# A change to a kernel

A Trainium2 kernel in Tile. Each change is traced through the code before it is run; then its result is given, and at the end why.

## The inputs

From the reference program:

~~~python
kernel_name = 'mk_audio_tower_d1_tok_aud1d512_c5a754'
~~~

The reference program's inputs, by name, type and shape:

~~~text
x: float32 [64, 80000]
L0_attn_Wk: float32 [512, 32]
L0_attn_bk: float32 [32]
L0_attn_Wq: float32 [512, 32]
L0_attn_bq: float32 [32]
L0_attn_Wv: float32 [512, 512]
L0_attn_bv: float32 [512]
L0_attn_set_weights: float32 [4]
L0_attn_pos_freqs: float32 [8]
L0_attn_Wg: float32 [512, 512]
L0_attn_bg: float32 [512]
L0_attn_pos_weight: float32 [1]
L0_attn_Wo: float32 [512, 512]
L0_attn_bo: float32 [512]
L0_ffn_Wg: float32 [512, 16]
L0_ffn_bg: float32 [16]
L0_ffn_We: float32 [16, 512, 512]
L0_ffn_be: float32 [16, 512]
~~~

## The kernel

This version passes the check below.

~~~python
import math
from contextlib import ExitStack
from itertools import chain
import numpy as np
import concourse.bacc as bacc
import concourse.bass as bass
import concourse.tile as tile
from concourse import mybir
from concourse._compat import with_exitstack
from concourse.bass_utils import run_bass_kernel_spmd
from concourse.masks import make_identity
F32 = mybir.dt.float32
I32 = mybir.dt.int32
AF = mybir.ActivationFunctionType
ALU = mybir.AluOpType
AX = mybir.AxisListType
B, L, D = 64, 157, 512
T_IN = 80000
P = 128
C = D // P
H = D // 2
GB = 4
NG = B // GB
LP = 160
Q = P // GB
NM = LP // Q
TAIL = NM - 1
SLOT = [0, 1, 3, 4, 2]
HT = P // 2
HN = HT + 2 * P
LT = L - Q * TAIL
BLOCK = [1, 2, 3, 0, 4]
SETS, PLANES = 4, 8
F = SETS * PLANES
E = 16
EPS = 1e-5
PI = math.pi
ROUND = 1.5 * 2.0**23
SEES = [(0, 4 * Q), (Q, 4 * Q), (2 * Q, 4 * Q), (0, LP), (2 * Q, 3 * Q)]
START = [sum(hi - lo for lo, hi in SEES[:n]) for n in range(NM)]
NS = sum(hi - lo for lo, hi in SEES)
ORDER = [TAIL, *range(TAIL)]
@with_exitstack
def audio_tower(ctx: ExitStack, tc: tile.TileContext, a, out):
    nc = tc.nc
    ctx.enter_context(tc.manual_schedule())
    pool = lambda name, bufs, **kw: ctx.enter_context(tc.tile_pool(name=name, bufs=bufs, **kw))
    const = pool("const", 1)
    p1 = pool("p1", 1)
    p2 = pool("p2", 2)
    small = pool("small", 8)
    ps_mm = pool("ps_mm", 4, space=bass.MemoryType.PSUM)
    dram = pool("dram", 2, space=bass.MemoryType.DRAM)
    def load(name, shape, src=None):
        t = const.tile(shape, F32, name=name, tag=name)
        nc.sync.dma_start(out=t, in_=a[name] if src is None else src)
        return t
    def psum():
        return ps_mm.tile([P, 2, 512], F32, tag="mm", name="mm")
    def bank():
        return psum()[:, 0, :]
    S = [{} for _ in range(NG)]
    sub = lambda *x: nc.vector.tensor_tensor(*x, ALU.subtract)
    add = lambda *x: nc.vector.tensor_tensor(*x, ALU.add)
    def half(x, m):
        return x[:, :, HN * m : HN * (m + 1)]
    def tile_of(x, n):
        return x[..., P * SLOT[n] : P * (SLOT[n] + 1)]
    def load_half(g, m):
        if g < NG:
            if m == 0:
                S[g]["xT"] = p1.tile([P, C, 2 * HN], F32, tag="xT", name="xT", bufs=2)
            nc.sync.dma_start(out=half(S[g]["xT"], m), in_=a["frames"][g, m])
    def fold_once(g, m, engine=nc.gpsimd):
        if g < NG:
            ft = half(S[g]["xT"], m)
            even = p2.tile([P, 2, HN], F32, tag="even", name="even")
            add(even, ft[:, :2], ft[:, 2:])
            engine.tensor_tensor(ft[:, :2], ft[:, :2], ft[:, 2:], ALU.subtract)
            S[g]["even", m] = even
    def fold_twice(g, m):
        if g < NG:
            ft, even = half(S[g]["xT"], m), S[g].pop(("even", m))
            add(ft[:, 2], even[:, 0], even[:, 1])
            sub(ft[:, 3], even[:, 0], even[:, 1])
            for n in range(2):
                to, by = ft[:, n], ft[:, 1 - n]
                nc.vector.scalar_tensor_tensor(to, by, lift[:, n : n + 1], to, ALU.mult, ALU.add)
    def load_raw(name, n, parts=(slice(None),)):
        t = p1.tile([P, C, n], F32, tag="we", name=name, bufs=GB)
        for of in parts:
            nc.sync.dma_start(out=t[:, of], in_=a[name][:, of])
        return t
    tables = p1.tile([P, 6 + C, P], F32, tag="we", name="tables", bufs=GB)
    nc.sync.dma_start(out=tables[:, :2], in_=a["tables"][:, :2])
    raw_kq = load_raw("wkq", 2 * F)
    nc.sync.dma_start(out=tables[:, 2:6], in_=a["tables"][:, 2:])
    raw_v = load_raw("wv", D, (slice(1, 2), slice(3, 4), slice(0, C, 2)))
    load_half(0, 0)
    nc.sync.dma_start(out=tables[:, 6:], in_=a["table_sums"].partition_broadcast(P))
    dct_e = load("dct_e", [P, 2, P])
    trig_o = load("trig_o", [P, 2, P + 1])
    lift = load("lift", [P, 2])
    load_half(0, 1)
    bv = load("bv", [P, D], a["bv"].partition_broadcast(P))
    raw_g = load_raw("wg", D)
    freqs = load("freqs", [2 * PLANES, 1])
    ptrig = load("ptrig", [2 * PLANES, 3])
    pos = p2.tile([2 * PLANES, LP], F32, tag="u", name="pos")
    nc.sync.dma_start(out=pos, in_=a["pos"])
    posw = load("posw", [P, 1], a["posw"].partition_broadcast(P))
    setw = load("setw", [2 * F, SETS], a["setw"].partition_broadcast(2 * F))
    setsel = load("setsel", [2 * F, SETS])
    hbg = load("hbg", [P, C], a["bg"])
    bkq = load("bkq", [P, 1])
    bo = load("bo", [P, D], a["bo"].partition_broadcast(P))
    hmask = load("hmask", [P, NS])
    load_half(1, 0)
    load_half(1, 1)
    wo = load("wo", [P, C, D])
    rwq = load("rwq", [P, E, C * GB])
    quad = load("quad", [P, GB, E])
    rbg = load("rbg", [P, GB, E], a["rbg"].partition_broadcast(P))
    revexp = load("revexp", [P, GB, E])
    rowbase = load("rowbase", [P, 3])
    wv = const.tile([P, C, D], F32, name="wv", tag="wv")
    wg = const.tile([P, C, D], F32, name="wg", tag="wg")
    wkq = const.tile([P, C, 2 * F], F32, name="wkq", tag="wkq")
    ident = const.tile([P, P], F32, name="ident", tag="ident")
    make_identity(nc, ident)
    mean = const.tile([P, P], F32, name="mean", tag="mean")
    nc.gpsimd.memset(mean, 1.0 / D)
    power = const.tile([P, NM], F32, name="power", tag="power")
    nc.gpsimd.memset(power, -0.5)
    quarter = const.tile([P, 1], F32, name="quarter", tag="quarter")
    nc.gpsimd.memset(quarter, PI / 2)
    def warm(n):
        ps = bank()
        for _ in range(n):
            nc.tensor.matmul(ps[:, :P], ident, ident, start=True, stop=True)
    PARTS = (((0, 1), (1, 3)), ((2, 1), (3, 3)), ((4, 0),), ((5, 2),))
    def through_dct(raw, k, to, start=True, stop=True, of=(0, 1)):
        last = len(PARTS[k]) - 1
        for i, (table, r) in enumerate(PARTS[k]):
            if i in of:
                nc.tensor.matmul(
                    to,
                    tables[:, table],
                    raw[:, r],
                    start=start and i == 0,
                    stop=stop and i == last,
                    skip_group_check=not stop,
                )
    def add_up(raw, n, tag, engine=nc.vector):
        total = p1.tile([P, 2, n], F32, tag=tag, name="total")
        engine.tensor_tensor(total, raw[:, :2], raw[:, 2:], ALU.add)
        engine.tensor_tensor(total[:, 0], total[:, 0], total[:, 1], ALU.add)
        return total[:, 0]
    def less_mean(total, k, to):
        nc.tensor.matmul(to, tables[:, 6 + k], total, start=False, stop=True, skip_group_check=True)
    def means(total, ps):
        nc.tensor.matmul(ps, mean, total, start=True, stop=True)
    def centre(raw, ps, n):
        sub(raw, raw, ps.unsqueeze(1).to_broadcast([P, C, n]))
    def moments(mv, h):
        st = small.tile([P, 6], F32, tag="st", name="st", bufs=4)
        nc.vector.bn_stats(st, h)
        nc.vector.bn_aggr(mv, st)
    def deviation(rstd, var):
        nc.gpsimd.tensor_scalar(rstd, var, EPS, None, ALU.add)
        nc.gpsimd.tensor_tensor(rstd, rstd, power[:, : rstd.shape[-1]], ALU.pow)
    def shifts(mean, rstd):
        shift = small.tile([P, NM], F32, tag="shift", name="shift")[:, : rstd.shape[-1]]
        nc.gpsimd.tensor_tensor(shift, mean, rstd, ALU.mult)
        nc.gpsimd.tensor_scalar(shift, shift, -1.0, None, ALU.mult)
        return shift
    def by_tokens(ps, x, n, w):
        for c in range(C):
            nc.tensor.matmul(ps, tile_of(x[:, c], n), w[:, c, :], start=(c == 0), stop=(c == C - 1))
        return ps
    deviations = [const.tile([P, Q], F32, name=f"dev{k}", tag=f"dev{k}") for k in range(2)]
    for x in deviations:
        nc.gpsimd.memset(x, 0.0)
    def embed(g, n):
        s = S[g]
        if n == 0:
            s["res"] = {}
            s["res2"] = []
        h = psum()
        h, odd = h[:, 0, :], h[:, 1, :].rearrange("p (n j) -> p n j", n=2)
        by_r = h.rearrange("p (j r) -> p r j", r=4)
        ft = tile_of(s["xT"], n)
        for i in range(2):
            nc.tensor.matmul(by_r[:, 2 * i, :], ft[:, 2 + i], dct_e[:, i, :], start=True, stop=True)
        for i in range(2):
            nc.tensor.matmul(odd[:, i, : P + 1], ft[:, i], trig_o[:, i, :], start=True, stop=True)
        s["h", n] = h, odd
    def residual(g, n):
        s = S[g]
        if n == TAIL:
            return p1.tile([P, D], F32, tag="res_t", name="res_t", bufs=3)
        if n % 2 == 0:
            s["res2"].append(p1.tile([P, 2, D], F32, tag="res", name="res", bufs=6))
        return s["res2"][-1][:, n % 2, :]
    def embed_statistics(g, n):
        s = S[g]
        if n == 0:
            s["mv"] = small.tile([P, NM, 2], F32, tag="mv", name="mv", bufs=2)
        h, odd = s.pop(("h", n))
        s["res"][n] = r = residual(g, n)
        of_r, to_r = (x.rearrange("p (j r) -> p r j", r=4) for x in (h, r))
        sines = p2.tile([P, P + 1], F32, tag="sines", name="sines")
        nc.scalar.copy(sines, odd[:, 1, : P + 1])
        nc.scalar.copy(to_r[:, 0::2, :], of_r[:, 0::2, :])
        add(to_r[:, 1, :], odd[:, 0, :P], sines[:, :P])
        sub(to_r[:, 3, :], odd[:, 0, 1 : P + 1], sines[:, 1 : P + 1])
        moments(s["mv"][:, SLOT[n], :], r)
    def embed_deviation(g, n):
        s = S[g]
        k = slice(SLOT[n], SLOT[n] + 1)
        s["rstd", n] = rstd = deviations[g % 2][:, k]
        deviation(rstd, s["mv"][:, k, 1])
    def embed_deviations(g, of=range(NM), known=False):
        s = S[g]
        lo, hi = min(SLOT[n] for n in of), max(SLOT[n] for n in of) + 1
        rstd, mv = deviations[g % 2][:, lo:hi], s["mv"][:, lo:hi]
        if not known:
            deviation(rstd, mv[:, :, 1])
        shift = shifts(mv[:, :, 0], rstd)
        more = small.tile([P, NM], F32, tag="more", name="more", bufs=6)[:, : hi - lo]
        nc.gpsimd.tensor_scalar(more, rstd, 1.0, None, ALU.add)
        for n in of:
            k = slice(SLOT[n] - lo, SLOT[n] - lo + 1)
            s["rstd", n] = rstd[:, k]
            s["st", n] = shift[:, k], more[:, k]
    def embed_res(g, n):
        s = S[g]
        shift, more = s.pop(("st", n))
        nc.scalar.activation(s["res"][n], s["res"][n], AF.Identity, bias=shift, scale=more)
    def add_bo(g, n):
        r = S[g]["res"][n]
        nc.gpsimd.tensor_tensor(r, r, bo, ALU.add)
    def keep_deviations(g):
        turned = p2.tile([P, Q], F32, tag="turned", name="turned")
        nc.vector.transpose(turned, deviations[g % 2])
        S[g]["row"] = row = dram.tile([NM, GB, Q], F32, tag="row", name="row")
        for i in range(GB):
            nc.sync.dma_start(out=row[:, i], in_=turned[Q * i : Q * i + NM])
    def spread_deviations(g):
        s = S[g]
        s["scale"] = scale = p2.tile([P, 2, HN], F32, tag="even", name="scale")
        row = s.pop("row").rearrange("s b t -> (s b t)")
        nc.sync.dma_start(out=scale.rearrange("p m t -> p (m t)"), in_=row.partition_broadcast(P))
    def scale_all(g):
        s = S[g]
        if g == 0:
            scale = psum()
            lo = 0
            for n in (0, 1, TAIL, TAIL, 2, 3):
                rows = slice(0, P) if n != TAIL else slice(0, HT) if lo < HN - 1 else slice(HT, P)
                m, at = divmod(lo, HN)
                w = rows.stop - rows.start
                nc.tensor.transpose(
                    scale[:, m, at : at + w], s["rstd", n][rows].to_broadcast([w, P]), ident[rows, rows]
                )
                lo += w
        else:
            scale = s.pop("scale")
        for m in range(2):
            x = half(s["xT"], m)
            nc.vector.tensor_tensor(x, x, scale[:, m, :HN].unsqueeze(1).to_broadcast([P, C, HN]), ALU.mult)
    def quarters(w):
        return [[w[:, 2 * k : 2 * k + 2, n * H : (n + 1) * H] for n in range(2)] for k in range(2)]
    def weight_sums(w, t, engine=nc.vector):
        (b11, b12), (b21, b22) = quarters(w)
        less = lambda *x: engine.tensor_tensor(*x, ALU.subtract)
        less(t[0], b12, b11)
        yield
        less(t[1], b22, t[0])
        yield
        less(t[3], b21, t[1])
        yield
        less(t[2], b22, b12)
        yield
    def factors(w, t):
        (b11, b12), (b21, b22) = quarters(w)
        return {1: b11, 2: b21, 3: b22, 4: t[3], 5: t[0], 6: t[1], 7: t[2]}
    def halves(x):
        return [[half(x, m)[:, 2 * k : 2 * k + 2] for k in range(2)] for m in range(2)]
    def alike(first, second):
        n = 2 * P
        yield first[:, :, :n], second[:, :, -n:]
        if first.shape[2] > n:
            yield first[:, :, n:], second[:, :, :-n]
    def token_sums(g, tail=True, engine=nc.vector):
        n = HN if tail else 2 * P
        blocks = S[g]["blocks"]
        (a11, a12), (a21, a22) = [[y[:, :, :n] for y in blocks[0]], [y[:, :, -n:] for y in blocks[1]]]
        S[g]["sums"] = made = {}
        def new(i):
            made[i] = p1.tile([P, 2, HN], F32, tag=f"sum{i}", name="sum")[:, :, :n]
            return made[i]
        for (to, x), (_, y) in zip(alike(new(0), a21), alike(made[0], a22)):
            engine.tensor_tensor(to, x, y, ALU.add)
        yield
        for (x, y), (_, to) in zip(alike(a11, a21), alike(a11, new(2))):
            engine.tensor_tensor(to, x, y, ALU.subtract)
        yield
        sub(new(1), made[0], a11)
        yield
        sub(new(3), a12, made[1])
        yield
    def operand(g, i):
        (a11, a12), (a21, a22) = S[g]["blocks"]
        return {1: a11, 2: a12, 4: a22}[i] if i in (1, 2, 4) else S[g]["sums"][{3: 3, 5: 0, 6: 1, 7: 2}[i]]
    ONTO = {2: 1, 4: 7, 3: 5}
    def room(g, i):
        held = S[g].setdefault("held", {})
        first = i not in ONTO
        ps = psum() if first else held.pop(ONTO[i])
        if i in ONTO.values():
            held[i] = ps
        return ps, first
    def product(g, i, fac):
        ps, first = room(g, i)
        ps = ps[:, :, :H]
        x, w = operand(g, i), fac[i]
        lhs = x[:, :, -2 * P :] if i in (4, 7) else x[:, :, : 2 * P]
        for b in range(2):
            for c in range(2):
                nc.tensor.matmul(
                    ps[:, b, :],
                    lhs[:, c, P * b : P * (b + 1)],
                    w[:, c, :],
                    start=(first and c == 0),
                    stop=(c == 1),
                    skip_group_check=not first,
                )
        return ps
    def gather(i, ps, c):
        (c11, c12), (c21, c22) = c
        if i == 1:
            nc.scalar.copy(c12, ps)
        elif i == 2:
            nc.scalar.copy(c11, ps)
        elif i in (4, 7):
            for (x, y), (_, to) in zip(alike(c12, ps), alike(c12, c21 if i == 4 else c22)):
                add(to, x, y)
        elif i == 5:
            for x, to in alike(ps, c22):
                add(to, x, to)
        else:
            add(c12, ps, c12)
    def value_buffer(g, n):
        s = S[g]
        if n == TAIL:
            s["v", n] = p1.tile([P, D], F32, tag="v_t", name="v_t")
        else:
            s["v2", n // 2] = v = p1.tile([P, 2, D], F32, tag="v", name="v", bufs=2)
            for b in range(2):
                s["v", n + b] = v[:, b, :]
    def value(g, n):
        s = S[g]
        s["vps", n] = by_tokens(psum()[:, 0, :], s["xT"], n, wv)
    def keep_value(g, n):
        s = S[g]
        if n % 2 == 0:
            value_buffer(g, n)
        ps = s.pop(("vps", n))
        if g == 0:
            nc.vector.scalar_tensor_tensor(s["v", n], ps, s["rstd", n], bv, ALU.mult, ALU.add)
        else:
            add(s["v", n], ps, bv)
    def value_product(g, i):
        S[g]["ps"] = i, product(g, i, fac_v)
    def keep_product(g):
        s = S[g]
        i, ps = s.pop("ps")
        if i == 1:
            value_buffer(g, 0)
            value_buffer(g, 2)
        gather(i, ps, [[s["v2", m][:, :, n : n + H] for n in (0, H)] for m in range(2)])
    def add_bv(g, m, of=slice(0, D)):
        v = S[g]["v2", m][:, :, of]
        by = bv[:, of].unsqueeze(1).to_broadcast([P, 2, of.stop - of.start])
        nc.gpsimd.tensor_tensor(v, v, by, ALU.add)
    sigp = const.tile([P, 1], F32, name="sigp", tag="sigp")
    sigp2 = const.tile([P, 1], F32, name="sigp2", tag="sigp2")
    wvec = const.tile([2 * F, 1], F32, name="wvec", tag="wvec")
    pf = const.tile([2 * PLANES, NM, Q], F32, name="pf", tag="pf")
    kf = const.tile([P, NM, GB, Q], F32, name="kf", tag="kf")
    qf = const.tile([P, NM, GB, Q], F32, name="qf", tag="qf")
    att = const.tile([P, 2, NS], F32, name="att", tag="att")
    share = const.tile([P, NS], F32, name="share", tag="share")
    def constants():
        nc.vector.tensor_scalar(hbg, hbg, 0.5, None, ALU.mult)
        sw = lambda name, n: small.tile([2 * F, n], F32, tag=name, name=name, bufs=1)
        mx, ex, sm, rs, pk = sw("sw1", 1), sw("sw2", SETS), sw("sw3", 1), sw("sw4", 1), sw("sw5", 1)
        nc.vector.tensor_reduce(mx, setw, AX.X, ALU.max)
        nc.vector.tensor_scalar(ex, setw, mx, None, ALU.subtract)
        nc.scalar.activation(ex, ex, AF.Exp)
        nc.scalar.activation(sigp, posw, AF.Tanh, scale=0.5)
        turns = p2.tile([2 * PLANES, LP], F32, tag="even", name="turns")
        nc.vector.tensor_scalar(turns, pos, freqs, None, ALU.mult)
        for _ in range(2):
            whole = p2.tile([2 * PLANES, LP], F32, tag="be", name="whole", bufs=1)
            nc.vector.tensor_scalar(whole, turns, ROUND, ROUND, ALU.add, ALU.subtract)
            rest = p2.tile([2 * PLANES, LP], F32, tag="even", name="rest")
            nc.vector.tensor_tensor(rest, turns, whole, ALU.subtract)
            turns = rest
        folded = p2.tile([2 * PLANES, LP], F32, tag="be", name="folded", bufs=1)
        nc.vector.scalar_tensor_tensor(folded, turns, ptrig[:, 0:1], turns, ALU.mult, ALU.max)
        nc.scalar.activation(pf, folded.rearrange("p (s t) -> p s t", t=Q), AF.Sin, bias=ptrig[:, 2:3], scale=ptrig[:, 1:2])
        nc.gpsimd.memset(kf[2 * F :], 0.0)
        nc.gpsimd.memset(qf[2 * F :], 0.0)
        yield
        nc.vector.tensor_reduce(sm, ex, AX.X, ALU.add)
        nc.vector.reciprocal(rs, sm)
        nc.vector.tensor_tensor(ex, ex, setsel, ALU.mult)
        nc.vector.tensor_reduce(pk, ex, AX.X, ALU.add)
        nc.vector.tensor_tensor(wvec, pk, rs, ALU.mult)
        nc.vector.tensor_scalar(sigp2, sigp, 1.0, None, ALU.add)
        nc.vector.tensor_scalar(sigp, sigp, 0.5, 0.5, ALU.mult, ALU.add)
        yield
        ps = bank()
        for n in range(NM):
            lo, hi = SEES[n]
            for i in range(GB):
                to = ps[Q * i : Q * (i + 1), START[n] : START[n] + hi - lo]
                nc.tensor.matmul(to, pf[:, SLOT[n]], pf[:, lo // Q : hi // Q], start=True, stop=True)
        nc.vector.scalar_tensor_tensor(share, ps[:, :NS], sigp2, hmask, ALU.mult, ALU.mult)
        yield
        rows = slice(2 * F, 2 * F + 2 * PLANES)
        for i in range(GB):
            nc.gpsimd.tensor_copy(kf[rows, :, i], pf)
            nc.vector.tensor_scalar(qf[rows, :, i], pf, sigp[: 2 * PLANES], -1.0, ALU.mult, ALU.mult)
        yield
    all_v = t_v = const.tile([P, 4, 2, H], F32, name="t_v", tag="t_v")
    t_o = const.tile([P, 4, 2, H], F32, name="t_o", tag="t_o")
    t_g = const.tile([P, 3, 2, H], F32, name="t_g", tag="t_g")
    t_g = [t_g[:, 0], t_g[:, 1], quarters(wg)[0][1], t_g[:, 2]]
    t_v, t_o = ([x[:, i] for i in range(4)] for x in (t_v, t_o))
    fac_v, fac_g, fac_o = factors(wv, t_v), factors(wg, t_g), factors(wo, t_o)
    def by_halves(ps):
        return ps[:, :, :HN]
    def project(g):
        s = S[g]
        ps = psum()[:, 0, :]
        for c in range(C):
            for k in range(2):
                nc.tensor.matmul(
                    ps[2 * F * k : 2 * F * (k + 1), :HN],
                    wkq[:, c, :],
                    half(s["xT"], k)[:, c],
                    start=(c == 0),
                    stop=(c == C - 1),
                )
        s["u"] = u = p2.tile([P, 2, HN], F32, tag="even", name="u")
        nc.scalar.activation(u[:, 0], ps[:, :HN], AF.Tanh, bias=bkq)
    def fold_phases(g):
        u = S[g]["u"]
        nc.vector.scalar_tensor_tensor(u[:, 1], u[:, 0], -1.0, u[:, 0], ALU.mult, ALU.max)
    def phasors(g, of=(0, 1)):
        u = S[g]["u"]
        for n, to in ((0, kf), (1, qf)):
            if n not in of:
                continue
            for k in range(2):
                rows = slice(2 * F * k + F * n, 2 * F * k + F * (n + 1))
                to_k = to.rearrange("p s b t -> p (s b t)")[:, HN * k : HN * (k + 1)]
                nc.scalar.activation(to_k[F : 2 * F], u[rows, 0], AF.Sin, scale=PI)
                nc.scalar.activation(to_k[:F], u[rows, 1], AF.Sin, bias=quarter[rows], scale=-PI)
    def weigh():
        nc.vector.tensor_scalar(qf[: 2 * F], qf[: 2 * F], wvec, None, ALU.mult)
    def gate_part(g, o):
        s = S[g]
        if o == 0:
            s["gT"] = p1.tile([P, C, 2 * HN], F32, tag="gT", name="gT")
        ps = psum()
        for k in range(2):
            for c in range(C):
                nc.tensor.matmul(
                    ps[:, k, :HN],
                    wg[:, c, o * P : (o + 1) * P],
                    half(s["xT"], k)[:, c],
                    start=(c == 0),
                    stop=(c == C - 1),
                )
        to = s["gT"][:, o].rearrange("p (m t) -> p m t", m=2)
        nc.scalar.activation(to, by_halves(ps), AF.Tanh, bias=hbg[:, o : o + 1], scale=0.5)
    def gate_product(g, i):
        s = S[g]
        if i == 1:
            s["gT"] = p1.tile([P, C, 2 * HN], F32, tag="gT", name="gT")
        (ps, first), rhs, w = room(g, i), operand(g, i), fac_g[i]
        for o in range(2):
            for c in range(2):
                nc.tensor.matmul(
                    ps[:, o, :HN],
                    w[:, c, o * P : (o + 1) * P],
                    rhs[:, c],
                    start=(first and c == 0),
                    stop=(c == 1),
                    skip_group_check=not first,
                )
        part = halves(s["gT"])
        if i != 2:
            gather(i, by_halves(ps), part)
        for k, m, n in ((2, 0, 0), (5, 1, 1), (3, 0, 1), (4, 1, 0)):
            if k == i:
                for o in range(2):
                    to = part[m][n][:, o]
                    c = 2 * n + o
                    of = ps[:, o, :HN] if i == 2 else to
                    nc.scalar.activation(to, of, AF.Tanh, bias=hbg[:, c : c + 1], scale=0.5)
    def scores(g):
        ps = bank()
        for n in range(NM):
            lo, hi = SEES[n]
            for i in range(GB):
                to = ps[Q * i : Q * (i + 1), START[n] : START[n] + hi - lo]
                nc.tensor.matmul(to, kf[:, SLOT[n], i], qf[:, lo // Q : hi // Q, i], start=True, stop=True)
        nc.vector.tensor_tensor(att[:, 0], ps[:, :NS], hmask, ALU.mult)
        nc.vector.tensor_tensor(att[:, 1], att[:, 0], share, ALU.add)
    def read(g, c):
        s = S[g]
        parts = [psum(), psum()]
        banks = [ps[:, b, : 2 * LP] for ps in parts for b in range(2)]
        for n in (3, 0, 1, 2, TAIL):
            for i in range(GB):
                q = slice(Q * i, Q * (i + 1))
                lo, hi = SEES[n]
                to = banks[i].rearrange("p (s t) -> p s t", s=2)[:, :, lo:hi]
                by = att[q, :, START[n] : START[n] + hi - lo]
                nc.tensor.matmul(
                    to, s["v", n][q, c * P : (c + 1) * P], by, start=(n == 3), stop=(n == TAIL)
                )
        for k, ps in enumerate(parts):
            of = slice(2 * k, 2 * k + 2)
            r = ps[:, :, : 2 * LP].rearrange("p b (s n t) -> p b s n t", s=2, n=NM)
            th = s["gT"][:, c].rearrange("p (n b t) -> p b n t", n=NM, b=GB)[:, of]
            for n, op in enumerate((ALU.mult, ALU.add)):
                nc.vector.tensor_tensor(th, r[:, :, n], th, op)
    def output_product(g, i):
        s = S[g]
        ps = product(g, i, fac_o)
        (r11, r12), (r21, r22) = ([r[:, :, n : n + H] for n in (0, H)] for r in s["res2"])
        last = g + 1 == NG
        more = lambda to, x: add(to, to, x)
        if i == 1:
            s["u"] = [p2.tile([P, 2, H], F32, tag="u", name="u") for _ in range(2)]
            nc.scalar.copy(s["u"][0], ps)
        first, second = s["u"]
        if i == 2:
            add(r11, ps, r11)
            if last:
                add_bias(g - 1, ORDER[0])
        elif i == 6:
            add(first, ps, first)
            more(r12, first)
            more(r21, first)
        elif i == 7:
            add(second, ps, first)
            more(r22, second)
        elif i == 5:
            add(r22, ps, r22)
        elif i == 3:
            add(r12, ps, r12)
        elif i == 4:
            add(r21, ps, r21)
            for of in ((2,), (3,)) if last else ((2, 3),):
                statistics2(g, of)
    def output_tail(g):
        s = S[g]
        r = s["res"][TAIL]
        add(r, by_tokens(psum()[:, 0, :], s["gT"], TAIL, wo), r)
    def statistics2(g, of):
        s = S[g]
        mv = small.tile([P, 2, 2], F32, tag="mv2", name="mv2", bufs=3)[:, : len(of)]
        for k, n in enumerate(of):
            moments(mv[:, k, :], s["res"][n])
        rstd = small.tile([P, 2], F32, tag="rstd", name="rstd", bufs=5)[:, : len(of)]
        deviation(rstd, mv[:, :, 1])
        shift = mv[:, :, 0] if at_end(g, of[0]) else shifts(mv[:, :, 0], rstd)
        for k, n in enumerate(of):
            s["st2", n] = rstd[:, k : k + 1], shift[:, k : k + 1]
    def at_end(g, n):
        return g + 1 == NG and n in (3, 0, 1)
    def normal2(g, n):
        s = S[g]
        if n == TAIL:
            x = p1.tile([P, D], F32, tag="v_t", name="x2_t")
        else:
            if n % 2 == 0:
                s["x22"] = p1.tile([P, 2, D], F32, tag="v", name="x2", bufs=2)
            x = s["x22"][:, n % 2, :]
        rstd, shift = s.pop(("st2", n))
        if at_end(g, n):
            nc.vector.tensor_scalar(x, s["res"][n], shift, rstd, ALU.subtract, ALU.mult)
        else:
            nc.scalar.activation(x, s["res"][n], AF.Identity, bias=shift, scale=rstd)
        s["x2", n] = x
    def turn_blocks(g, n):
        s = S[g]
        if n == TAIL:
            s["blocks2"] = p1.tile([P, C * GB, LP], F32, tag="gT", name="turned2")
        to = s["blocks2"].rearrange("p (q c) t -> p c q t", c=C)[..., Q * n : Q * (n + 1)]
        nc.vector.transpose(to, s.pop(("x2", n)).rearrange("p (c q t) -> p c q t", c=C, q=GB))
    def move_blocks(g):
        s = S[g]
        x = p1.tile([P, GB, C, LP], F32, tag="x2T", name="x2T")
        of = s["blocks2"].rearrange("p (q c) t -> p q c t", c=C)
        moves = [(b, q) for b in range(GB) for q in range(GB)]
        for k, (b, q) in enumerate(moves):
            if k == 10:
                yield
            queue = nc.sync if k < 10 else nc.gpsimd
            queue.dma_start(out=x[Q * q : Q * (q + 1), b], in_=of[Q * b : Q * (b + 1), q])
        s["x2T"] = x.rearrange("p b c t -> p c b t")
        yield
    def turn_x2(g, n, copy=nc.scalar.copy):
        s = S[g]
        if n == TAIL:
            x = p1.tile([P, C, 2 * HN], F32, tag="xT", name="x2T_last", bufs=2)
            s["x2T"] = x.rearrange("p c (b t) -> p c b t", b=GB)
        x, tr = s.pop(("x2", n)), bank()
        for c in range(C):
            nc.tensor.transpose(tr[:, c * P : (c + 1) * P], x[:, c * P : (c + 1) * P], ident)
        copy(s["x2T"][:, :, :, Q * n : Q * (n + 1)], tr.rearrange("p (c b t) -> p c b t", c=C, b=GB))
    def xsum(g, lo, hi):
        total = p2.tile([P, C * GB], F32, tag="xsum", name="xsum")
        nc.vector.tensor_reduce(total, S[g]["blocks2"][:, :, lo:hi], AX.X, ALU.add)
        return total
    def route(g):
        s = S[g]
        s["early"] = xsum(g, 0, 2 * Q)
    def route_own(g):
        s = S[g]
        late, total = s.pop("late"), s.pop("early")
        add(total, total, late)
        part = p2.tile([P, E, C * GB], F32, tag="u", name="part")
        nc.vector.tensor_tensor(part, rwq, total.unsqueeze(1).to_broadcast([P, E, C * GB]), ALU.mult)
        each = p2.tile([P, E], F32, tag="each", name="each")
        nc.vector.tensor_reduce(each, part, AX.X, ALU.add)
        own = p2.tile([P, GB, E], F32, tag="own", name="own")
        nc.vector.tensor_tensor(own, quad, each.unsqueeze(1).to_broadcast([P, GB, E]), ALU.mult)
        s["own"] = own.rearrange("p b e -> p (b e)")
    def route_all(g):
        s = S[g]
        ps = bank()[:, : GB * E]
        nc.tensor.matmul(ps, mean, s.pop("own"), start=True, stop=True)
        s["all"] = ps.rearrange("p (b e) -> p b e", b=GB), D / L
    def route_tokens(g):
        s = S[g]
        s["each"] = ps = bank()[:, :L]
        rwg = s.pop("rwg")
        for c in range(C):
            for b in range(GB):
                nc.tensor.matmul(
                    ps[Q * b : Q * (b + 1), :], rwg[:, c, :], s["x2T"][:, c, b, :L], start=(c == 0), stop=(c == C - 1)
                )
    def route_sum(g):
        s = S[g]
        s["tot"] = tot = p2.tile([P, 1], F32, tag="tot", name="tot")
        nc.vector.tensor_reduce(tot, s.pop("each"), AX.X, ALU.add)
    def route_spread(g):
        s = S[g]
        ps = bank()[:, :P]
        nc.tensor.matmul(ps, s.pop("tot").to_broadcast([P, P]), ident, start=True, stop=True)
        s["all"] = ps.rearrange("p (b e) -> p b e", b=GB)[:, :, :E], 1.0 / L
    t = lambda name, shape, dt=F32: p2.tile(shape, dt, tag=name, name=name)
    wide = [P, GB, E]
    over = lambda x: x.unsqueeze(2).to_broadcast(wide)
    def pick(g):
        s = S[g]
        lg, scale = s.pop("all")
        s["logit"] = logit = t("logit", wide)
        nc.vector.scalar_tensor_tensor(logit, lg, scale, rbg, ALU.mult, ALU.add)
        s["top"] = top = t("top", [P, GB])
        nc.vector.tensor_reduce(top, logit, AX.X, ALU.max)
        score = t("score", wide)
        nc.vector.tensor_tensor(score, logit, over(top), ALU.is_equal)
        nc.vector.tensor_tensor(score, score, revexp, ALU.mult)
        s["rev"] = rev = t("rev", [P, GB])
        nc.vector.tensor_reduce(rev, score, AX.X, ALU.max)
    def fetch(g, rooms=(), parts=1, between=lambda: None):
        s = S[g]
        ws = [
            rooms[b] if b < len(rooms) else p1.tile([P, C * D], F32, tag="we", name="we", bufs=GB) for b in range(GB)
        ]
        n = C * D // parts
        of = a["we"].rearrange("r (k n) -> (r k) n", k=parts)
        for k in range(parts):
            rows = t("rows", [P, GB], I32)
            base = rowbase[:, parts + k - 1 : parts + k]
            nc.vector.tensor_scalar(rows, s["rev"], float(-P * parts), base, ALU.mult, ALU.add)
            if k:
                between()
            for b in range(GB):
                nc.gpsimd.indirect_dma_start(
                    out=ws[b][:, n * k : n * (k + 1)],
                    out_offset=None,
                    in_=of,
                    in_offset=bass.IndirectOffsetOnAxis(ap=rows[:, b : b + 1], axis=0),
                )
        s["ws"] = [w.rearrange("p (c o) -> p c o", c=C) for w in ws]
    def pick_gate(g):
        s = S[g]
        logit, top, rev = (s.pop(k) for k in ("logit", "top", "rev"))
        nc.vector.tensor_tensor(logit, logit, over(top), ALU.subtract)
        nc.scalar.activation(logit, logit, AF.Exp)
        expf = t("expf", [P, 1])
        for i in range(GB):
            q = slice(Q * i, Q * (i + 1))
            nc.vector.tensor_scalar(expf[q], rev[q, i : i + 1], -1.0, float(E), ALU.mult, ALU.add)
        s["expi"] = expi = t("expi", [P, 1], I32)
        nc.vector.tensor_copy(expi, expf)
        den = t("den", [P, 1])
        for i in range(GB):
            q = slice(Q * i, Q * (i + 1))
            nc.vector.tensor_reduce(den[q], logit[q, i], AX.X, ALU.add)
        s["gate"] = gate = t("gate", [P, 1])
        nc.vector.reciprocal(gate, den)
    def bias(g):
        s = S[g]
        s["be"] = be = p2.tile([P, D], F32, tag="be", name="be", bufs=1)
        nc.gpsimd.indirect_dma_start(
            out=be,
            out_offset=None,
            in_=a["be"],
            in_offset=bass.IndirectOffsetOnAxis(ap=s["expi"], axis=0),
        )
    def add_bias(g, n):
        s = S[g]
        nc.vector.scalar_tensor_tensor(s["res"][n], s["be"], s["gate"], s["res"][n], ALU.mult, ALU.add)
    def expert_chunk(g, n, c, ps):
        s = S[g]
        for i in range(GB):
            nc.tensor.matmul(
                ps[Q * i : Q * (i + 1), :],
                s["x2T"][:, c, i, Q * n : Q * (n + 1)],
                s["ws"][i][:, c, :],
                start=(c == 0),
                stop=(c == C - 1),
            )
    def expert_out(g, n, ps):
        s = S[g]
        o, at = s["res"][n], Q * BLOCK[n]
        nc.vector.scalar_tensor_tensor(o, ps, s["gate"], o, ALU.mult, ALU.add)
        for i in range(GB):
            for lo, hi in ((0, Q),) if n < TAIL else ((0, Q // 2), (Q // 2, LT)):
                queue = nc.sync if g + 1 < NG or i % 2 == 0 else nc.scalar
                if g + 2 == NG and n in ORDER[1:4]:
                    queue = nc.gpsimd
                queue.dma_start(out=out[GB * g + i, at + lo : at + hi, :], in_=o[Q * i + lo : Q * i + hi, :])
    def expert(g, n, between=lambda c: None):
        ps = psum()
        for c in range(C):
            between(c)
            expert_chunk(g, n, c, ps[:, 0, :])
        between(C)
        expert_out(g, n, ps[:, 0, :])
    def first_values():
        consts = constants()
        warm(8)
        new_kq = bank()[:, : C * 2 * F].rearrange("p (c n) -> p c n", c=C)
        for k in range(C):
            through_dct(raw_kq, k, new_kq[:, k], start=k == 0, stop=False)
        total_kq = add_up(raw_kq, 2 * F, "sum2")
        made = [psum(), psum()]
        of = [ps[:, b, :] for ps in made for b in range(2)]
        for i in range(2):
            for k in range(2):
                through_dct(raw_v, k, of[k], stop=False, of=(i,))
        total = add_up(raw_v, D, "x2T")
        total_g = add_up(raw_g, D, "gT", nc.gpsimd)
        for k in range(2, C):
            through_dct(raw_v, k, of[k], stop=False)
        for m in range(2):
            fold_once(0, m, nc.vector)
            fold_twice(0, m)
        for k in range(C):
            less_mean(total, k, of[k])
            if k % 2:
                nc.scalar.copy(wv[:, k - 1 : k + 1], made[k // 2])
        for k in range(C):
            less_mean(total_kq, k, new_kq[:, k])
        nc.scalar.copy(wkq, new_kq)
        embed(0, 0)
        embed(0, 1)
        embed_statistics(0, 0)
        embed_deviation(0, 0)
        embed_statistics(0, 1)
        embed_deviation(0, 1)
        value(0, 0)
        value(0, 1)
        keep_value(0, 0)
        embed(0, 2)
        embed(0, 3)
        keep_value(0, 1)
        embed_statistics(0, 2)
        embed_deviation(0, 2)
        embed_statistics(0, 3)
        embed_deviation(0, 3)
        next(consts)
        fold_once(1, 0)
        value(0, 2)
        embed(0, TAIL)
        embed_statistics(0, TAIL)
        embed_deviation(0, TAIL)
        embed_deviations(0, known=True)
        keep_value(0, 2)
        value(0, 3)
        mean_g = bank()
        means(total_g, mean_g)
        centre(raw_g, mean_g, D)
        fold_twice(1, 0)
        for n in range(NM):
            embed_res(0, n)
        value(0, TAIL)
        keep_value(0, 3)
        keep_value(0, TAIL)
        scale_all(0)
        next(consts)
        made = [psum(), psum()]
        for k in range(C):
            through_dct(raw_g, k, made[k // 2][:, k % 2])
        nc.scalar.copy(wg[:, :2], made[0])
        fold_once(1, 1)
        embed(1, 0)
        project(0)
        nc.scalar.copy(wg[:, 2:], made[1])
        fold_phases(0)
        embed_statistics(1, 0)
        embed(1, 1)
        next(consts)
        phasors(0, (0,))
        next(consts)
        embed_statistics(1, 1)
        phasors(0, (1,))
    def first_gate():
        made = chain(weight_sums(wv, t_v), weight_sums(wo, t_o))
        def weights():
            next(made)
            next(made)
        gate_part(0, 0)
        weigh()
        fold_twice(1, 1)
        add_bo(0, 0)
        gate_part(0, 1)
        weights()
        scores(0)
        embed(1, 2)
        embed_statistics(1, 2)
        for n in (1, 2, 3, TAIL):
            add_bo(0, n)
        weights()
        weights()
        gate_part(0, 2)
        for n in (3, TAIL):
            embed(1, n)
            embed_statistics(1, n)
        embed_deviations(1)
        keep_deviations(1)
        spread_deviations(1)
        weights()
        gate_part(0, 3)
        for n in range(NM):
            embed_res(1, n)
        load_half(2, 0)
        load_half(2, 1)
    def project_and_values(g):
        project(g)
        made = S[g].pop("made")
        turn_blocks(g - 1, TAIL)
        turn_blocks(g - 1, 2)
        fold_phases(g)
        turn_blocks(g - 1, 3)
        value_product(g, 1)
        keep_product(g)
        normal2(g - 1, 0)
        normal2(g - 1, 1)
        value(g, TAIL)
        next(made)
        if g == 1:
            for n in (2, 3, TAIL):
                add_bo(g, n)
        turn_blocks(g - 1, 0)
        keep_value(g, TAIL)
        turn_blocks(g - 1, 1)
        moves = move_blocks(g - 1)
        next(moves)
        S[g - 1]["late"] = xsum(g - 1, 2 * Q, L)
        value_product(g, 2)
        keep_product(g)
        add_bv(g, 0, slice(0, H))
        next(moves)
        phasors(g)
        value_product(g, 6)
        keep_product(g)
        route(g - 1)
        value_product(g, 7)
        keep_product(g)
        route_own(g - 1)
        value_product(g, 5)
        keep_product(g)
        next(made)
        fold_once(g + 1, 0)
        value_product(g, 4)
        keep_product(g)
        route_all(g - 1)
        pick(g - 1)
        fetch(g - 1)
        value_product(g, 3)
        keep_product(g)
        weigh()
        fold_twice(g + 1, 0)
    def gate(g):
        ahead = g + 1 < NG
        for i in (1, 6, 2, 7, 5, 4, 3):
            gate_product(g, i)
            if i == 1:
                pick_gate(g - 1)
                bias(g - 1)
                fold_once(g + 1, 1)
                add_bv(g, 0, slice(H, D))
                add_bv(g, 1)
            if i == 5 and not ahead:
                scores(g)
            if i == 5:
                fold_twice(g + 1, 1)
            for n in {6: (0,), 2: (1,), 3: (2, 3, TAIL)}.get(i, ()) if ahead else ():
                embed(g + 1, n)
                embed_statistics(g + 1, n)
    def experts_and_embedding(g):
        new = g + 1
        scores(g)
        embed_deviations(new)
        add_bias(g - 1, TAIL)
        add_bias(g - 1, 0)
        expert(g - 1, TAIL)
        load_half(g + 2, 0)
        load_half(g + 2, 1)
        for n in (1, 2, 3):
            add_bias(g - 1, n)
        for n in range(NM):
            embed_res(new, n)
        expert(g - 1, 0)
        keep_deviations(new)
        expert(g - 1, 1)
        spread_deviations(new)
    def attention(g):
        ahead = g + 1 < NG
        if ahead and g > 0:
            for n in range(NM):
                add_bo(g + 1, n)
        if g == 0:
            for _ in weight_sums(wg, t_g, nc.gpsimd):
                pass
        for c in range(C):
            read(g, c)
            if c == 1 and ahead and g > 0:
                expert(g - 1, 2)
                expert(g - 1, 3)
        S[g]["blocks"] = halves(S[g]["gT"])
        made = token_sums(g, tail=False)
        if g == 0:
            for n in (0, 1):
                add_bo(1, n)
        for i in (1, 2, 6, 7, 5, 4, 3):
            output_product(g, i)
            if i == 1:
                for _ in range(4):
                    next(made)
                if ahead:
                    scale_all(g + 1)
                output_tail(g)
                statistics2(g, (TAIL,))
            elif i == 6:
                normal2(g, TAIL)
            elif i == 5 and ahead:
                S[g + 1]["blocks"] = halves(S[g + 1]["xT"])
                S[g + 1]["made"] = later = token_sums(g + 1, engine=nc.gpsimd)
                next(later)
                next(later)
        for of in ((0, 1),) if ahead else ((0,), (1,)):
            statistics2(g, of)
        normal2(g, 2)
        normal2(g, 3)
        if not ahead:
            normal2(g, 0)
    for g in range(NG):
        if g == 0:
            first_values()
            first_gate()
        else:
            project_and_values(g)
            gate(g)
            if g + 1 < NG:
                experts_and_embedding(g)
            else:
                S[g]["rwg"] = rwg = p2.tile([P, C, Q], F32, tag="sines", name="rwg")
                nc.sync.dma_start(out=rwg, in_=a["rwg"])
        attention(g)
    g = NG - 1
    expert(g - 1, ORDER[0])
    normal2(g, 1)
    turn_x2(g, TAIL)
    turn_x2(g, 2)
    turn_x2(g, 3, nc.vector.tensor_copy)
    turn_x2(g, 0)
    turn_x2(g, 1, nc.vector.tensor_copy)
    spare = p1.tile([P, C, 2 * HN], F32, tag="xT", name="spare", bufs=2)
    flat = [x.rearrange("p c o -> p (c o)") for x in (wv, wg, spare)]
    flat[2] = flat[2][:, : C * D]
    def biases():
        pick_gate(g)
        bias(g)
    def routes(c):
        if c == 1:
            route_tokens(g)
            route_sum(g)
        elif c == 2:
            route_spread(g)
            pick(g)
            fetch(g, [*flat, all_v.rearrange("p i c o -> p (i c o)")], 2, biases)
    add_bias(g - 1, ORDER[1])
    expert(g - 1, ORDER[1], routes)
    add_bias(g - 1, ORDER[2])
    expert(g - 1, ORDER[2])
    for n in (3, 4):
        add_bias(g - 1, ORDER[n])
        expert(g - 1, ORDER[n])
    last = psum()
    banks = [last[:, 0, :], *(bank() for _ in range(3)), last[:, 1, :]]
    order = [TAIL, *range(TAIL)]
    for c in range(2):
        for n, ps in zip(order, banks):
            expert_chunk(g, n, c, ps)
    for n in order:
        add_bias(g, n)
    for n, ps in zip(order, banks):
        for c in range(2, C):
            expert_chunk(g, n, c, ps)
        expert_out(g, n, ps)
def _constants():
    k = np.arange(D)[:, None].astype(np.float64)
    t = np.arange(D)[None, :].astype(np.float64)
    dct = np.cos(np.pi * (2.0 * t + 1.0) * k / (2.0 * D))
    scale = np.full((D, 1), np.sqrt(2.0 / D))
    scale[0, 0] = np.sqrt(1.0 / D)
    dct = (scale * dct).astype(np.float32)
    ahead = slice(0, P)
    angle = np.pi * (2.0 * np.arange(P)[:, None] + 1.0) / (2.0 * D)
    j = np.arange(P + 1)[None, :]
    cosines = np.sqrt(2.0 / D) * np.cos(angle) * np.where(j < P, np.cos(4 * j * angle), 0.0)
    sines = np.sqrt(2.0 / D) / np.cos(angle) * np.sin(4 * j * angle)
    tables = [cosines[:, :P].T, cosines[:, 1:].T, sines[:, :P].T, -sines[:, 1:].T, dct[0::4, ahead], dct[2::4, ahead]]
    def trig(half, n, turn):
        rows = np.array([[-1.0, -turn, PI / 2]] * half + [[1.0, turn, 0.0]] * half)
        return np.tile(rows, (n, 1)).astype(np.float32)
    at = np.concatenate([np.arange(Q * BLOCK[n], Q * (BLOCK[n] + 1)) for n in np.argsort(SLOT)])
    norm = 1.0 / np.sqrt(np.float64(PLANES) * (at + 1))
    causal = (np.arange(LP)[:, None] <= at[None, :]) * norm[None, :] * (at < L)[None, :]
    causal[L:] = 0.0
    masks = [causal[Q * BLOCK[n] : Q * (BLOCK[n] + 1), lo:hi] for n, (lo, hi) in enumerate(SEES)]
    setsel = np.tile(np.repeat(np.eye(SETS), PLANES, axis=0), (2, 1))
    f = lambda x: np.ascontiguousarray(x, dtype=np.float32)
    sums = [x.sum(axis=0) for x in tables]
    table_sums = np.concatenate([sums[0] + sums[1], sums[2] + sums[3], sums[4], sums[5]]) / -D
    return {
        "dct_e": f(np.stack([dct[0::4, ahead].T, dct[2::4, ahead].T], axis=1)),
        "trig_o": f(np.stack([cosines, sines], axis=1)),
        "tables": f(np.stack(tables, axis=1)),
        "table_sums": f(table_sums),
        "lift": f(np.concatenate([np.tan(angle), -np.sin(angle) * np.cos(angle)], axis=1)),
        "ptrig": trig(PLANES, 1, 2 * PI),
        "pos": f(np.tile(at, (2 * PLANES, 1))),
        "hmask": f(0.5 * np.tile(np.concatenate(masks, axis=1), (GB, 1))),
        "setsel": f(setsel),
        "quad": f(np.repeat(np.kron(np.eye(GB), np.ones((Q, 1)))[:, :, None], E, axis=2)),
        "revexp": f(np.tile(E - np.arange(E), (P, GB, 1))),
        "rowbase": f(np.stack([n * (np.arange(P) + P * E) + k for n, k in ((1, 0), (2, 0), (2, 1))], axis=1)),
    }
def _rows(w):
    return np.ascontiguousarray(w.reshape(C, P, w.shape[-1]).transpose(1, 0, 2))
def _fourths(w):
    return np.ascontiguousarray(w.reshape(P, C, w.shape[-1]))
def _quarters(w):
    return np.ascontiguousarray(np.tile(w.reshape(C, GB, Q, E).transpose(2, 3, 1, 0), (GB, 1, 1, 1)).reshape(P, E, C * GB))
def _frames(x):
    x = np.pad(x, [(0, 0), (0, LP * D - T_IN)]).reshape(NG, GB, NM, Q, C, P)
    x = np.stack([x[..., 0, :], x[..., 1, ::-1], x[..., 3, ::-1], x[..., 2, :]], axis=4)
    x = x[:, :, np.array(BLOCK)[np.argsort(SLOT)]].transpose(0, 5, 4, 2, 1, 3).reshape(NG, P, C, 2, HN)
    return np.ascontiguousarray(x.transpose(0, 3, 1, 2, 4))
def kernel(**inputs):
    w = {k.removeprefix("L0_"): np.asarray(v) for k, v in inputs.items()}
    wk, wq, bk, bq = (w[f"attn_{k}"] for k in ("Wk", "Wq", "bk", "bq"))
    arrays = {
        "frames": _frames(w["x"]),
        "wkq": _fourths(np.concatenate([wk, wq], axis=1)),
        "bkq": np.concatenate([bk, bq, bk, bq])[:, None],
        "setw": w["attn_set_weights"],
        "wv": _fourths(w["attn_Wv"]),
        "bv": w["attn_bv"],
        "wg": _fourths(w["attn_Wg"]),
        "bg": np.ascontiguousarray(w["attn_bg"].reshape(C, P).T),
        "freqs": np.concatenate([w["attn_pos_freqs"]] * 2)[:, None],
        "posw": w["attn_pos_weight"],
        "wo": _rows(w["attn_Wo"]),
        "bo": w["attn_bo"],
        "rwg": _rows(np.pad(w["ffn_Wg"], [(0, 0), (0, Q - E)])),
        "rwq": _quarters(w["ffn_Wg"]),
        "rbg": np.tile(w["ffn_bg"], (GB, 1)),
        "we": np.ascontiguousarray(w["ffn_We"].reshape(E, C, P, D).transpose(0, 2, 1, 3)).reshape(
            E * P, C * D
        ),
        "be": w["ffn_be"],
        **_constants(),
    }
    nc = bacc.Bacc("TRN2", target_bir_lowering=False, num_devices=1)
    aps = {
        k: nc.dram_tensor(f"in_{k}", v.shape, mybir.dt.from_np(v.dtype), kind="ExternalInput").ap()
        for k, v in arrays.items()
    }
    out = nc.dram_tensor("out", (B, L, D), F32, kind="ExternalOutput").ap()
    with tile.TileContext(nc) as tc:
        audio_tower(tc, aps, out)
    r = run_bass_kernel_spmd(nc, [{f"in_{k}": v for k, v in arrays.items()}], core_ids=[0])
    return r.results[0]["out"]
~~~

## The check

Each version is built for the chip and then run in the instruction-level simulator with its race detector on. The run must end, and the outputs must be finite and agree with the reference within bounds. A version can fail by a data race, a semaphore race, a deadlock, NaN or inf, wrong values, a read of memory that it has not written, or a refusal by the build. The simulator fills memory that was never written with NaN and refuses most reads of bytes that still belong to an earlier tile. Tile gives a tile its slot at its first write; tiles of one tag take their slots in the order in which the code first writes them, while other ready work may be reordered; a deadlock over slots is found when the kernel is built.

## Change 1, to the kernel above

~~~diff
--- before.py
+++ after.py
@@ -949,6 +949,11 @@
         keep_deviations(new)
         expert(g - 1, 1)
         spread_deviations(new)
+    def value_sums(g):
+        S[g]["blocks"] = halves(S[g]["xT"])
+        S[g]["made"] = made = token_sums(g, engine=nc.gpsimd)
+        next(made)
+        next(made)
     def attention(g):
         ahead = g + 1 < NG
         if ahead and g > 0:
@@ -961,6 +966,8 @@
             read(g, c)
             if c == 1 and ahead and g > 0:
                 expert(g - 1, 2)
+                scale_all(g + 1)
+                value_sums(g + 1)
                 expert(g - 1, 3)
         S[g]["blocks"] = halves(S[g]["gT"])
         made = token_sums(g, tail=False)
@@ -972,17 +979,14 @@
             if i == 1:
                 for _ in range(4):
                     next(made)
-                if ahead:
-                    scale_all(g + 1)
+                if g == 0:
+                    scale_all(1)
                 output_tail(g)
                 statistics2(g, (TAIL,))
             elif i == 6:
                 normal2(g, TAIL)
-            elif i == 5 and ahead:
-                S[g + 1]["blocks"] = halves(S[g + 1]["xT"])
-                S[g + 1]["made"] = later = token_sums(g + 1, engine=nc.gpsimd)
-                next(later)
-                next(later)
+            elif i == 5 and g == 0:
+                value_sums(1)
         for of in ((0, 1),) if ahead else ((0,), (1,)):
             statistics2(g, of)
         normal2(g, 2)
~~~

### Trace

1. The diff, hunk by hunk.
 - Hunk 1 adds `value_sums(g)`. It sets `S[g]["blocks"]` from xT, makes `S[g]["made"]` from `token_sums(g, engine=nc.gpsimd)` and advances it twice. This writes pool p1 tags sum0 and sum2.
 - Hunk 2 calls `scale_all(g + 1)` and `value_sums(g + 1)` in the `c == 1` branch of the read loop, for g = 1 to 14. It touches xT, the tag "even" scale tile, sum0 and sum2.
 - Hunk 3 leaves `scale_all(1)` at `i == 1` for g = 0 only.
 - It also leaves `value_sums(1)` at `i == 5` for g = 0 only.

2. Names and keys. `value_sums` sets "blocks", "made" and (inside `token_sums`) "sums" on `S[g + 1]`. The attention of g then sets `S[g]["blocks"]` and `S[g]["sums"]`, a different dictionary. `project_and_values(g + 1)` pops "made" from `S[g + 1]`. Every name is bound before it is read, so no Python fault arises.

3. Early scaling for g = 1. Is the scale tile written first? `experts_and_embedding(1)` runs `spread_deviations(2)`, which writes `s["scale"]` by DMA, and it stands before `attention(1)`. Are all unscaled reads of xT of group 2 done? `embed(2, n)` for n = 0, 1, 2, 3, TAIL is issued in `gate(1)`. Those matmuls precede in code, and Tile orders the write after the reads. `scale_all(2)` then multiplies [P, C, 320] for each of two halves on Vector, SBUF by SBUF, as it did at its old place. `embed_res(2, n)` reads "res" and not xT. The early scale is right in value, which closes this one.

4. Operands of the sums. `token_sums(2, engine=nc.gpsimd)` reads xT after `scale_all(2)` in code order, so the values are the scaled ones. GpSimd reads and writes SBUF only, which the Trainium skill (GPSIMD Engine Reference) permits. This is legal.

5. Slots of the sum tags. `new(i)` is `p1.tile([P, 2, HN], F32, tag=f"sum{i}", name="sum")[:, :, :n]`, and p1 is `pool("p1", 1)`. So each of sum0..sum3 has exactly one slot. The question is in which order the tiles of sum0 are first written, and whether each is released before the next one needs the slot.

6. Order for g = 0. `made = token_sums(0, tail=False)` is advanced four times at `i == 1`, writing sum0, sum2, sum1 and sum3 of group 0. The products run 1, 2, 6, 7, 5: product 6 reads sum1, 7 reads sum2, 5 reads sum0. After product 5, `value_sums(1)` writes sum0 and sum2. All readers of the earlier sum0 and sum2 are already issued by then, so the slots come free. This trip works.

7. Order for g = 1 after the change. Before `attention(1)`, the sums of group 1 made from xT are last read in `gate(1)`: gate_product 6 (sum1), 7 (sum2), 5 (sum0), 3 (sum3). All four slots can come free. In the read loop at c = 1, `value_sums(2)` writes sum0 as tile X0 and sum2 as tile X2. Then c = 2 and 3 run, and `made = token_sums(1, tail=False)` is built. After output_product 1, four `next(made)` calls want sum0 (tile Y0), sum2 (Y2), sum1 (Y1) and sum3 (Y3).

8. Who still reads X0? The first `next(made)` of `project_and_values(2)` runs `sub(new(1), made[0], a11)`, reading X0. `value_product(2, 5)` reads it through `operand(2, 5)`, which is `S[2]["sums"][0]`, and `gate_product(2, 5)` reads it again. X2 is read by value_product 7 and gate_product 7 of group 2. All of these stand after `attention(1)` in the code. So the slot of sum0 frees only after `gate_product(2, 5)`.

9. What does Y0 wait for? Y0's first write is `engine.tensor_tensor(to, x, y, ALU.add)` on Vector, because the output sums use the default engine. It needs the single sum0 slot, hence the release of X0, hence `gate_product(2, 5)` on TensorE. That matmul lies behind `output_product(1, 5)`, whose left operand is Y0. TensorE therefore cannot reach the gate product until Y0 exists. The loop is closed: Y0 -> release of X0 -> gate_product(2, 5) -> output_product(1, 5) -> Y0.

10. Could reordering rescue it? The kernel enters `tc.manual_schedule()`. Suppose ready work may nevertheless move. A data path remains that does not rest on queue order. `sub(new(1), made[0], a11)` of group 2 reads X0 and must take the sum1 slot, whose preceding tile in code order is Y1. Y1 is written by `sub(new(1), made[0], a11)` of group 1, which reads Y0. So X0's reader needs Y1 to be written and released, Y1 needs Y0, and Y0 needs X0 released. No schedule breaks that cycle.

11. Would the two tiles instead share bytes silently, giving a race or wrong values? Tile gives a slot at the first write and hands it on only after a release that depends on all accessors. X0 has accessors to come, so the slot is not handed over. The outcome is a stall, not an overwrite.

12. Remaining places. Groups 2 to 14 repeat the same pattern, group 2 with `value_sums(3)` ahead of `token_sums(2)`. Group 15 has `ahead` false and skips the branch. PSUM is untouched for g > 0, because `scale_all` there takes the scale from SBUF. No buffer grows, so there is no space question.

13. Weighing. The early scaling and the operands hold up. The single slot of sum0 (and likewise sum2) is taken by group g + 1's input sums while group g's output sums still have to pass through it. This happens at g = 1 on every schedule and needs no timing. The forecast is a circular wait over slots, found when the kernel is built.

Verdict before the run: it deadlocks (chance of passing: 3 in 100).

### Result

The version deadlocked.

~~~text
DeadlockException: Deadlock detected!
Tile sum_1436 (needed by I-1437, InstTensorTensor from kernel.py::304) is waiting for a slot of tag 'sum0' of pool 'p1' (bufs=1); all of that tag's slots are held by sum_1348.
If the tiles on a line above must be live at the same time, raise bufs= for their tag or give some of them another tag.
  line 1131, in kernel: with tile.TileContext(nc) as tc:
~~~

## Trying a fix

Steps 8 to 10 found it: sum_1436, first written by I-1437, is Y0, and sum_1348 is X0, holding the one slot of sum0. sum2 has the same slip. Output sums of groups 1 to 14 need other bytes; x2T is free between expert(g - 1, 3) and move_blocks(g).

~~~diff
--- before.py
+++ after.py
@@ -293,5 +293,5 @@
         if first.shape[2] > n:
             yield first[:, :, n:], second[:, :, :-n]
-    def token_sums(g, tail=True, engine=nc.vector):
+    def token_sums(g, tail=True, engine=nc.vector, into=None):
         n = HN if tail else 2 * P
         blocks = S[g]["blocks"]
@@ -299,5 +299,9 @@
         S[g]["sums"] = made = {}
         def new(i):
-            made[i] = p1.tile([P, 2, HN], F32, tag=f"sum{i}", name="sum")[:, :, :n]
+            if into is None:
+                to = p1.tile([P, 2, HN], F32, tag=f"sum{i}", name="sum")
+            else:
+                to = into[:, i]
+            made[i] = to[:, :, :n]
             return made[i]
         for (to, x), (_, y) in zip(alike(new(0), a21), alike(made[0], a22)):
@@ -971,5 +975,8 @@
                 expert(g - 1, 3)
         S[g]["blocks"] = halves(S[g]["gT"])
-        made = token_sums(g, tail=False)
+        into = None
+        if ahead and g > 0:
+            into = p1.tile([P, 4, 2, HN], F32, tag="x2T", name="output_sums")
+        made = token_sums(g, tail=False, into=into)
         if g == 0:
             for n in (0, 1):
~~~

The output sums no longer wait for X0 or X2, so the early calls can stay. The borrowed tile takes 4 * 2 * 320 * 4 = 10240 bytes per partition, exactly the size of x2T, so no pool grows. Its previous readers end at expert(g - 1, 3), and its own at output_product(g, 3). Group 15 keeps the sum tags because x2T is still needed there. The remaining risk is a second slot cycle or a race that the deadlock hid. Chance of passing: 88 in 100.

The patched version passed the check.

The run confirms that the version builds and passes with both early calls kept; it was not run on a chip. The patch cures the fault and keeps the whole change. x2T has one slot, so `move_blocks(g)` must wait for the last reader of the output sums in groups 1 to 14, `output_product(g, 3)`; its data already come after that product, through `statistics2` and `normal2` of blocks 0 and 1. The run does not test the sum2 side alone.

## Why change 1 failed

Two rules decide the case. A tile waits while every slot of its tag is held, as the message reports. A slot is handed on only after all accessors of its tile. Before the change, group g + 1's sums were made at `elif i == 5 and ahead`, after `output_product(g, 5)`, the last reader of group g's sum0; product 7 had already read sum2.

On a chip. The build stops while the instructions are being ordered, so no program exists and nothing reaches a chip.

The trace in hindsight. The deciding steps 7 to 9 hold, and step 10 adds the path through sum1, which holds without relying on TensorE's queue order. The failing version stopped before any run, so step 3's finding on the early scale was first exercised by the patched version, which keeps that call and passes. The repetition at group 2 in step 12 follows from the code but is not named in the message.

To carry over. When a producer is moved earlier into a single-slot tag, list every later first write of that tag up to the moved tile's last reader. If any use of the moved tile that is still to come depends on such a write, by data, by queue order or through another slot, the build deadlocks.
